# A change to a kernel

A Trainium2 kernel in raw Bass. Each change is traced through the code before it is run; then its result is given, and at the end why.

## The inputs

From the reference program:

~~~python
kernel_name = 'mk_prb_d2_jaxref_r4_6b225a'
~~~

The reference program's inputs, by name, type and shape:

~~~text
L0_attn_x: float32 [2, 2048, 256]
L0_attn_c_attn_w: float32 [256, 768]
L0_attn_c_attn_b: float32 [768]
L0_attn_c_proj_w: float32 [256, 256]
L0_attn_c_proj_b: float32 [256]
L0_ffn_ln_g: float32 [256]
L0_ffn_ln_b: float32 [256]
L0_ffn_abel_w: float32 [256, 256]
L0_ffn_abel_b: float32 [256]
L0_ffn_gate_w_moe: float32 [256, 8]
L0_ffn_gate_b_moe: float32 [8]
L0_ffn_w1: float32 [8, 256, 1024]
L0_ffn_b1: float32 [8, 1024]
L0_ffn_w2: float32 [8, 1024, 256]
L0_ffn_b2: float32 [8, 256]
L0_ffn_gens: float32 [3, 256, 256]
L0_ffn_mix_w: float32 [512, 1]
L0_ffn_mix_b: float32 [1]
L1_attn_in_proj_w: float32 [1024, 256]
L1_attn_conv_w: float32 [512, 1, 4]
L1_attn_conv_b: float32 [512]
L1_attn_x_proj_w: float32 [48, 512]
L1_attn_dt_proj_w: float32 [512, 16]
L1_attn_dt_proj_b: float32 [512]
L1_attn_A_log: float32 [512, 16]
L1_attn_D: float32 [512]
L1_attn_out_proj_w: float32 [256, 512]
L1_ffn_weight: float32 [256, 256]
L1_ffn_alpha: float32 [1]
L1_ffn_bias: float32 [256]
~~~

## The kernel

This version passes the check below. Parts that the changes do not touch are left out, as marked.

~~~python
# ... lines 1 to 3 stand in the diff
F32 = mybir.dt.float32
BF16 = mybir.dt.bfloat16
I32 = mybir.dt.int32
ALU = mybir.AluOpType
ACT = mybir.ActivationFunctionType
AX = mybir.AxisListType
ds = bass.ds
P = 128
B, S, D = 2, 2048, 256
T = B * S
NT = T // P
KD = D // P
H, HS = 16, 16
# ... lines 17 to 19 left out
NROT = 3
EPS = 1e-5
CH = 512
TPC = CH // P
NC = T // CH
CPB = S // CH
QT = S // P
HG = 4
NG = B * H // HG
GPB = NG // B
GR = HG * HS
AG = D + E
QPART = (0, 0, 1, 0, 2, 1)
KPART = (0, 1, 0, 2, 0, 1)
# ... lines 34 to 38 left out
KI = INNER // P
NS = 16
# ... lines 41 to 48 left out
SPLIT = 8
TWICE = 2
DEEP = 3
class Chain:
    def __init__(self, eng, sem):
        self.eng, self.sem, self.base, self.turn, self.n = eng, sem, 0, 0, 0
# ... lines 55 to 59 left out
    def mark(self, ins):
        ins.then_inc(self.sem, 1)
        self.n += 1
        return self.base + self.turn + self.n
    def link(self, ins):
        self.eng.wait_ge(self.sem, self.mark(ins))
    def straight(self):
        self.base, self.n = self.base + self.n, 0
    def settle(self):
        self.eng.wait_ge(self.sem, self.base + self.turn + self.n)
# ... lines 70 to 88 left out
def period_plan(with_exp, with_max):
    out, m, late = [], 0, []
    for n in range(NE if with_exp else 0):
        out.append(("score", n))
        if n % HG == HG - 1 and n > HG:
            step = n // HG - 1
# ... lines 95 to 112 left out
UNITS = KI * 8
def unit_of(k):
    n, u = divmod(k, UNITS)
    return n, n % 2, u // 8, u % 8 // 2, u % 2
def job_table():
# ... lines 118 to 128 left out
    number, bank, before, last = {}, {}, {}, {}
    for i, (job, b) in enumerate(out):
        number[job], bank[job], before[job] = i, b, last.get(b, -1) + 1
# ... lines 132 to 139 stand in the diff
        ctx.enter_context(nc.allow_non_contiguous_dma(reason="vectors of a few hundred elements"))
        def sb(name, shape, dt=F32, at=ctx):
            return at.enter_context(nc.sbuf_tensor(name, shape, dt))
        def sem(name):
            return ctx.enter_context(nc.semaphore(name))
        def dram(name, shape, dt=F32):
            return nc.dram_tensor(name, shape, dt, kind="Internal").ap()
        def row(t):
            return t.rearrange("(a n) -> a n", a=1)
        def cols(t):
            return t.rearrange("(k p) -> p k", p=P)
# ... lines 151 to 154 left out
        qk_d = dram("qk_parts", [3, 2, NG * GR, S], BF16)
        v_d = dram("v_rows", [T, D])
        xr_d = dram("residual_rows", [T, D])
        ab_d = dram("abel_rows", [T, D])
        at_d = dram("attn_rows", [T, D])
        max_d = dram("max_rows", [CPB, 3, HG * CH], BF16)
        x1_d = dram("x1_rows", [T, D])
        x2_d = dram("x2_rows", [T, D])
# ... lines 163 to 168 stand in the diff
        inw = sb("inw", [P, KD, 2 * INNER])
        cw = sb("cw", [P, KI, TAPS])
        cb = sb("cb", [P, KI])
        xpw = sb("xpw", [P, KI, NX])
        dtw = sb("dtw", [2 * NS + RANK, INNER])
        dtb = sb("dtb", [P, KI])
        A = sb("A", [P, KI, NS])
# ... lines 176 to 182 left out
        slot = sb("slot", [P, NT, TOPK], I32, at=m0)
# ... lines 184 to 227 left out
        X, XN = (X0, X1), (XN0, XN1)
# ... lines 229 to 298 left out
        tsum = sb("tsum", [P, 8], at=m3)
        m3.close()
        m0.close()
# ... lines 302 to 312 stand in the diff
        xs = sb("xs", [P, 2, KI, CH])
        zs = sb("zs", [P, 2, KI, CH])
        dt = sb("dt", [P, 2, KI, CH])
        dtx = sb("dtx", [P, 2, KI, CH])
        te = sb("te", [P, KI, CH])
        tl = sb("tl", [P, KI, CH])
# ... lines 319 to 321 left out
        dA = sb("dA", [P, ARING, 2, CH])
        hh = sb("hh", [P, HRING, 2, CH])
# ... lines 324 to 343 left out
        s_qk = [[sem(f"s_qk{i}{j}") for j in range(2)] for i in range(2)]
# ... lines 345 to 349 left out
        s_mn, s_mr, s_mrow = sem("s_mn"), sem("s_mr"), [sem(f"s_mrow{i}") for i in range(CPB)]
# ... lines 351 to 359 left out
        s_x1c, s_x1e, s_x1r, s_x1n, s_x1t, s_x1T, s_x1d = (sem(n) for n in ("s_x1c", "s_x1e", "s_x1r", "s_x1n", "s_x1t", "s_x1T", "s_x1d"))
        s_x1b, s_co = sem("s_x1b"), [sem(f"s_co{i}") for i in range(2)]
        s_lw, s_xin, s_xo, s_od = sem("s_lw"), [sem(f"s_xin{i}") for i in range(2)], sem("s_xo"), sem("s_od")
# ... lines 363 to 370 stand in the diff
            eng.wait_ge(s_phase, 5 * k)
        def alone(eng):
            eng.sem_inc(s_alone, 1)
# ... lines 374 to 376 left out
        def _(sp):
            sp.dma_start(X0[:, :, :], x_t[:, 0:NT // 2, :]).then_inc(s_x[0], 16)
            sp.sem_inc(s_x2d, 16)
            sp.sem_inc(s_sent, 1)
            sp.sem_inc(s_qd, 64)
            sp.sem_inc(s_vd, 16)
            sp.sem_inc(s_ad, 16)
            sp.sem_inc(s_aod, 16)
            sp.dma_start(wqkv[:, :, :], fat(aw)).then_inc(s_w, 16)
            sp.dma_start(bqk[:, :], cols(ab[0:2 * D])).then_inc(s_w, 16)
            sp.dma_start(bvb[:, 0, :], row(ab[2 * D:3 * D]).broadcast_to([P, D])).then_inc(s_w, 16)
            sp.dma_start(wag[:, :, 0:D], fat(abel_w)).then_inc(s_w, 16)
            sp.dma_start(wag[:, :, D:AG], fat(gate_w)).then_inc(s_w, 16)
            sp.dma_start(lng[:, 0, :], cols(ln_g)).then_inc(s_w, 16)
            sp.dma_start(lng[:, 1, :], cols(ln_b)).then_inc(s_w, 16)
            sp.dma_start(bpj[:, 0, :], row(pb).broadcast_to([P, D])).then_inc(s_w, 16)
            sp.dma_start(mixw[:, :, :], mix_w.rearrange("(a k n) c -> a k (n c)", a=1, k=2).broadcast_to([P, 2, D])).then_inc(s_w, 16)
            sp.dma_start(mixb[:, :], row(mix_b).broadcast_to([P, 1])).then_inc(s_w, 16)
# ... lines 395 to 401 left out
            def load_stack(g, par, w, part):
                half = slice(part * (S // 2), (part + 1) * (S // 2))
                for c in range(len(QPART)):
                    src = qk_d[(QPART, KPART)[w][c], w, ds(g * GR, GR), half].rearrange("(h d) t -> d h t", h=HG)
                    sp.dma_start((qs, ks)[w][par][c * HS:(c + 1) * HS, :, half], src).then_inc(s_qk[par][part], 16)
# ... lines 407 to 443 left out
            def store_max(g, par, qc):
# ... lines 445 to 447 left out
                sp.dma_start(qs[par][ROWS:FULL, :, qc * CH:(qc + 1) * CH],
                             max_d[qc].rearrange("a (h n) -> a h n", h=HG)).then_inc(s_mrow[qc], 16)
# ... lines 450 to 452 left out
            def period(g, par, plan, base, more, stack):
# ... lines 454 to 457 left out
                for r, u in enumerate(ring_of(plan)):
# ... lines 459 to 471 left out
            sp.dma_start(tw[:, :, :], fat(tern_wt)).then_inc(s_tw, 16)
            sp.dma_start(alph[:, :], row(alpha).broadcast_to([P, 1])).then_inc(s_tw, 16)
# ... lines 474 to 480 stand in the diff
            for c in range(NBLK // 8):
                sp.dma_start(rows(xs_d)[:, c * 8:(c + 1) * 8, :], zero[:, :, :].broadcast_to([P, 8, D])).then_inc(s_zd, 16)
# ... lines 483 to 487 left out
            with sp.Fori(0, NG // 2 - 1) as i:
# ... lines 489 to 491 left out
            period(NG - 2, 0, FULL_PLAN, NM + (NG - 2) * NR, True, False)
            period(NG - 1, 1, LAST_PLAN, NM + (NG - 1) * NR, False, False)
            sp.wait_ge(s_aod, 16 * (NG * CPB + 1))
# ... lines 495 to 498 left out
            sp.dma_start(b2b[:, :, :], b2.rearrange("(a e) n -> a e n", a=1).broadcast_to([P, E, D])).then_inc(s_b, 16)
# ... lines 500 to 504 left out
            sp.sem_inc(s_ys[0], 16)
            sp.sem_inc(s_ys[1], 16)
# ... lines 507 to 526 left out
            def load_chunk(c):
                for k, src in enumerate((rows(at_d), rows(ab_d), rows(xr_d))):
                    sp.dma_start(inx[:, c % DEEP, k, :, :], src[:, c * TPC:(c + 1) * TPC, :]).then_inc(s_ci[c % DEEP], 16)
# ... lines 530 to 548 left out
                sp.wait_ge(s_co[a], 16 * (NC // 2))
            sp.wait_ge(s_x1d, 16 * NC)
# ... lines 551 to 570 stand in the diff
            po = Chain(pool, c_pool)
            pool.memset(bag[:, 0, :], 0.0).then_inc(s_zero, 1)
            pool.memset(ones_b[:, :], 1.0).then_inc(s_const, 1)
            po.mark(pool.memset(idf[:, :], 0.0))
            po.mark(pool.memset(idb[:, :], 0.0))
            po.mark(pool.memset(mask_q[:, :], 0.0))
            po.mark(pool.memset(kid[:, :, :, :], 0.0))
            pool.memset(ones_r[:, :], 1.0).then_inc(s_const, 1)
            pool.memset(ones_s[:, :], 1.0).then_inc(s_const, 1)
            po.settle()
# ... lines 581 to 594 left out
            pool.sem_inc(s_pos, 1)
            pool.wait_ge(s_w, 10 * 16)
            for n in range(NC):
# ... lines 598 to 601 left out
                pool.tensor_tensor(xr, xr, bpj[:, :, :].broadcast_to(BIG), ALU.add).then_inc(s_xr, 1)
                pool.wait_ge(s_ac, n + 2)
                pool.wait_ge(s_adot, n)
                pool.tensor_tensor(abm, ABc[:, :, :], mixw[:, 0:1, :].broadcast_to(BIG), ALU.mult).then_inc(s_abm, 1)
# ... lines 606 to 617 left out
            def scatter(c):
# ... lines 619 to 627 left out
                pool.sem_inc(s_sent, 1)
# ... lines 629 to 651 left out
            pool.wait_ge(s_pv, (NG - 2) * STEPS + 2)
# ... lines 653 to 665 left out
            pool.sem_inc(s_bz, 1)
# ... lines 667 to 677 left out
            def biased(c):
# ... lines 679 to 681 left out
                pool.tensor_tensor(x1o[:, c % 2, :, :], x1c[:, :, :], tbb[:, :, :].broadcast_to(BIG), ALU.add).then_inc(s_x1b, 1)
# ... lines 683 to 687 left out
            for c in range(NC):
# ... lines 689 to 692 left out
                    gather(c + DEEP)
                if c + 2 < NC:
# ... lines 695 to 701 stand in the diff
            po.mark(pool.memset(fold[:, :, :], 1.0))
            po.settle()
            for j in range(4):
                po.link(pool.affine_select(out=pick8[:, :, :], in_=pick8[:, :, :], compare_op=ALU.not_equal, fill=1.0,
                                           base=-32 * j, pattern=[[-8, 4], [-1, 8], [0, NS]], channel_multiplier=1))
            po.link(pool.affine_select(out=pickBC[:, :, :], in_=pickBC[:, :, :], compare_op=ALU.not_equal, fill=1.0,
                                       base=0, pattern=[[-NS, 2], [0, 8], [-1, NS]], channel_multiplier=1))
            po.link(pool.affine_select(out=fold[:, :, :], in_=fold[:, :, :], compare_op=ALU.is_ge, fill=0.0,
                                       base=0, pattern=[[P, 4], [-NS, 32]], channel_multiplier=1))
# ... lines 711 to 735 stand in the diff
                    pool.wait_ge(s_xo, n * 16 + 16)
# ... lines 737 to 770 stand in the diff
            add(NC - 1, 1)
            stage_end(pool, 5)
        @block.scalar
        def _(act):
            ac = Chain(act, c_act)
# ... lines 776 to 782 left out
            act.sem_inc(s_ac, 1)
            act.sem_inc(s_qf, 2)
            def abel_gate(n):
                act.wait_ge(s_abm, n + 1)
                for t in range(TPC):
                    i = n * TPC + t
                    ins = act.activation(abm[:, t, :], abm[:, t, :], ACT.Copy, accum_out=adot[:, i:i + 1])
                ins.then_inc(s_adot, 1)
            def first_norm(n):
                act.wait_ge(s_var, 3 * (n // CPB) + 2)
                for t in range(TPC):
                    i = n * TPC + t
                    j = i % (NT // 2)
                    ins = act.activation(XN[n // CPB][:, j, :], X[n // CPB][:, j, :], ACT.Identity, bias=sm[:, 5, i:i + 1], scale=sm[:, 4, i:i + 1])
                ins.then_inc(s_xn, 1)
            def second_norm(n):
# ... lines 799 to 802 left out
                for t in range(TPC):
                    i = n * TPC + t
                    ins = act.activation(x2h[:, t, :], XN[n // CPB][:, i % (NT // 2), :], ACT.Copy, scale=sm[:, 10, i:i + 1])
                ins.then_inc(s_x2h, 1)
            first_norm(0)
            second_norm(0)
            for n in range(NC):
                act.wait_ge(s_tx, n + 1)
                act.wait_ge(s_vp, n + 1)
                act.activation(xTc[:, :, :], ps[:, 0:2, :], ACT.Copy).then_inc(s_xT, 1)
                for m in range(4):
                    act.wait_ge(s_qp, n * 4 + (m + 1))
                    act.wait_ge(s_q3, n * 4 + (m if m > 1 else 1))
                    act.activation(qf[:, m % 2, :], ps[:, 4 + m % 2, :], ACT.Identity, bias=bqk[:, m:m + 1]).then_inc(s_qf, 1)
# ... lines 817 to 830 left out
                if n == 2:
                    act.wait_ge(s_nrm, 3)
                    act.activation(gb[:, :, :, :], gt[:, :, :, :], ACT.Copy, scale=nrm[:, 1:2]).then_inc(s_scaled, 1)
                    act.activation(er[:, :, :, :], ga[:, :, :, :], ACT.Copy, scale=nrm[:, 1:2]).then_inc(s_scaled, 1)
            abel_gate(NC - 1)
            def horner(k):
                for g in range(NROT):
                    act.wait_ge(s_hor, (TAYLOR - k) * NROT + g + 1)
                    act.activation(er[:, g, :, :], ps[:, 4 + g, :].rearrange("p (k n) -> p k n", k=KD), ACT.Copy,
                                   scale=1.0 / k).then_inc(s_hev, 1)
            horner(TAYLOR)
            act.wait_ge(s_top, 1)
            act.activation(sm[:, 2, :], sm[:, 1, :], ACT.Exp).then_inc(s_tex, 1)
# ... lines 844 to 890 left out
            act.sem_inc(s_gelu, 2)
            def columns(i, par):
                act.wait_ge(s_tp, i + 1)
                act.wait_ge(s_hid, i + 1)
                for k in range(KD):
                    ins = act.activation(xgT[:, par, k, :], ps[:, 6, k * P:(k + 1) * P], ACT.Identity,
                                         bias=lng[:, 1, k:k + 1], scale=lng[:, 0, k:k + 1])
                ins.then_inc(s_xgT, 1)
# ... lines 899 to 916 left out
            def gate_exp(c):
                act.wait_ge(s_gz, c + 1)
                act.activation(ge[:, c % 2, :], gz[:, c % 2, 0, :], ACT.Exp, scale=-1.0).then_inc(s_ge, 1)
            def weighted(c):
# ... lines 921 to 923 left out
                for t in range(TPC):
                    ins = act.activation(mot[:, c % 2, t, :], yg[:, c % DEEP, t, 0, 0:D], ACT.Copy, scale=gw[:, c % 2, 0, t:t + 1])
                ins.then_inc(s_mo0, 1)
                act.wait_ge(s_ci[c % DEEP], c // DEEP * 48 + 48)
                for t in range(TPC):
                    ab = inx[:, c % DEEP, 1, t, :]
                    ins = act.activation(ab, ab, ACT.Copy, scale=gm[:, c % 2, t:t + 1])
                ins.then_inc(s_abg, 1)
            def front_columns(c):
# ... lines 933 to 935 left out
                act.activation(atT[:, :, :], ps[:, 0:2, :], ACT.Copy).then_inc(s_atT, 1)
                act.wait_ge(s_mop, c + 1)
                act.activation(moT[:, :, :], ps[:, 2:4, :], ACT.Copy).then_inc(s_moT, 1)
            def last_columns(c):
# ... lines 940 to 943 left out
                act.activation(x1T[:, :, :], ps[:, 6:8, :], ACT.Copy).then_inc(s_x1T, 1)
            def deviation_1(c):
                act.wait_ge(s_x1e, c + 1)
                ac.link(act.activation(x1l[:, :], x1e[:, :], ACT.Ln))
                act.activation(x1r[:, :], x1l[:, :], ACT.Exp, scale=-0.5).then_inc(s_x1r, 1)
# ... lines 949 to 962 left out
            last_columns(NC - 1)
            stage_end(act, 4)
# ... lines 965 to 970 stand in the diff
            def take_c(m, d):
                act.wait_ge(s_jfull, JOB[f"c{d}", m] + 1)
                if d == 0 and m > 1:
                    act.wait_ge(s_red, UNITS // 2 * (m - 1))
                act.activation(xs[:, m % 2, d, :], ps[:, BANK[f"c{d}", m], :], ACT.Identity, bias=cb[:, d:d + 1]).then_inc(s_jfree, 1)
            def silu_x(m):
                act.wait_ge(s_jfree, JOB["c3", m] + 1)
                act.activation(xs[:, m % 2, :, :], xs[:, m % 2, :, :], ACT.Silu).then_inc(s_xs, 1)
                act.preload_act_table_set(LOGEXP)
            def halo(m):
                act.wait_ge(s_none, 3)
                tail = none[:, :, :] if m % CPB == 0 else xraw[:, :, CH:]
                ac.link(act.activation(xraw[:, :, 0:TAPS - 1], tail, ACT.Copy))
            def take_xp(m):
                act.wait_ge(s_jfull, JOB["xp", m] + 1)
                act.activation(xps[:, :], ps[0:NX, BANK["xp", m], :], ACT.Copy).then_inc(s_jfree, 1)
            def take_dt(m, d):
                b = BANK[f"dt{d}", m]
                act.wait_ge(s_jfull, JOB[f"dt{d}", m] + 1)
# ... lines 990 to 1004 stand in the diff
                    act.wait_ge((s_Bu, s_Ch)[w], (2, 1)[w] * UNITS * (m - 1))
                act.activation((Bb, Cb)[w][:, m % 2, :], ps[:, BANK["BC"[w], m], :], ACT.Copy).then_inc(s_jfree, 1)
            def take_z(m, d):
                act.wait_ge(s_jfull, JOB[f"z{d}", m] + 1)
                act.activation(zs[:, m % 2, d, :], ps[:, BANK[f"z{d}", m], :], ACT.Copy).then_inc(s_jfree, 1)
            def silu_z(m):
                act.wait_ge(s_jfree, JOB["z3", m] + 1)
                act.activation(zs[:, m % 2, :, :], zs[:, m % 2, :, :], ACT.Silu).then_inc(s_zs, 1)
                act.preload_act_table_set(LOGEXP)
            def take_o(n, a):
                act.wait_ge(s_jfull, JOB[f"o{a}", n] + 1)
                if n:
# ... lines 1017 to 1026 stand in the diff
                take_c(0, d)
            silu_x(0)
            halo(1)
            take_xp(0)
# ... lines 1031 to 1054 stand in the diff
                    take_x(n + 1, (0, 1, 2, 4).index(u))
                if u in (6, 8, 10, 13):
                    take_c(n + 1, (6, 8, 10, 13).index(u))
# ... lines 1058 to 1063 left out
                if u == 20:
                    take_dt(n + 1, 0)
                if u in (21, 22):
# ... lines 1067 to 1074 stand in the diff
                    silu_z(n + 1)
            take_o(NC - 1, 0)
            take_o(NC - 1, 1)
            stage_end(act, 5)
        @block.vector
        def _(dve):
# ... lines 1081 to 1083 left out
            def moments(h):
                own, v = slice(h * (NT // 2), (h + 1) * (NT // 2)), half_rows(h)
                dve.wait_ge(s_x[h], 16)
                for i in range(NT // 2):
                    dv.mark(dve.bn_stats(st[:, h * (NT // 2) + i, :], X[h][:, i, :]))
                dv.settle()
# ... lines 1090 to 1111 left out
            dve.sem_inc(s_q3, 1)
            dve.sem_inc(s_vc, 1)
            dve.sem_inc(s_lc, 1)
# ... lines 1115 to 1122 left out
            def norm_scale():
# ... lines 1124 to 1129 left out
                dve.tensor_single_scalar(nrm[:, 1:2].bitcast(I32), nri[:, 3:4], 23, ALU.logical_shift_left).then_inc(s_nrm, 1)
# ... lines 1131 to 1311 left out
            def gate_out(c):
# ... lines 1313 to 1321 left out
                dve.sem_inc(s_gw, 1)
            def moe(c):
                dve.wait_ge(s_mo0, c + 1)
                for t in range(TPC):
                    m = mot[:, c % 2, t, :]
                    ins = dve.scalar_tensor_tensor(out=m, in0=yg[:, c % DEEP, t, 1, 0:D], scalar=gw[:, c % 2, 1, t:t + 1],
                                                   in1=m, op0=ALU.mult, op1=ALU.add)
                ins.then_inc(s_mo, 1)
# ... lines 1330 to 1344 left out
            def normed(c):
# ... lines 1346 to 1352 left out
                for t in range(TPC):
                    ins = dve.tensor_scalar(x1n[:, t, :], x1c[:, t, :], x1v[:, t, 0:1], x1q[:, t:t + 1], ALU.subtract, ALU.mult)
                    dv.mark(ins)
                dv.settle()
                dve.sem_inc(s_x1n, 1)
# ... lines 1358 to 1381 left out
            for d in range(KI):
                for j in range(TAPS):
                    dv.mark(dve.tensor_scalar(Cd[:, d, j, :], idf[:, :], cw[:, d, j:j + 1], None, ALU.mult))
            dv.settle()
            dve.sem_inc(s_wts, 1)
            dve.wait_ge(s_expA, 1)
            dve.wait_ge(s_pick8, 1)
# ... lines 1389 to 1410 stand in the diff
                if a == 0:
                    dve.wait_ge(s_dA, k + 1)
                    if k >= HRING:
                        dve.wait_ge(s_Ch, k - HRING + 1)
                    if n % CPB:
# ... lines 1416 to 1422 stand in the diff
            def gate_y(n, d):
# ... lines 1424 to 1440 stand in the diff
                    gate_y(n - 1, KI - 1)
                scan(k, 1)
            gate_y(NC - 1, KI - 1)
            stage_end(dve, 5)
        @block.tensor
        def _(pe):
            def mm(o, lhsT, rhs, start=True, stop=True, **kw):
                return pe.matmul(o, lhsT, rhs, start=start, stop=stop, **kw)
# ... lines 1449 to 1451 left out
            def norms():
                pe.wait_ge(s_nrm, 1)
                pe.wait_ge(s_qf, 2 * 4 + 2)
                for g in range(NROT + 1):
                    for k in range(KD):
                        last = mm(half(4 + g // 2, g % 2), ones_s[:, :], gb[:, min(g, NROT - 1), k, :], k == 0, k == KD - 1)
# ... lines 1458 to 1486 left out
            def first_square(g):
                pe.wait_ge(s_hev, (TAYLOR + 1) * NROT)
                pe.sem_inc(s_sqe, 2 * NROT)
# ... lines 1490 to 1511 left out
            pe.sem_inc(s_t2, 1)
            pe.sem_inc(s_vp, 1)
# ... lines 1514 to 1628 left out
            series = [(horner, (k, g)) for k in range(SPLIT - 1, 0, -1) for g in range(NROT)]
# ... lines 1630 to 1735 left out
            mm(ps[:, 3, 0:1], ones_s[:, :], tsum[:, 2:3]).then_inc(s_tern, 1)
# ... lines 1737 to 1755 left out
            def project_x(m, d):
                o = begin(f"x{d}", m)
                if d == 0:
                    pe.wait_ge(s_xin[m % 2], m // 2 * 16 + 16)
                for i in range(KD):
                    last = mm(o, inw[:, i, d * P:(d + 1) * P], xin[:, m % 2, i, :], i == 0, i == KD - 1)
                last.then_inc(s_jfull, 1)
            def conv(m, d, part):
                o = begin(f"c{d}", m)
                if part == 0:
                    pe.wait_ge(s_jfree, JOB[f"x{d}", m] + 1)
                for j in (2 * part, 2 * part + 1):
                    last = mm(o, Cd[:, d, j, :], xraw[:, d, j:j + CH], j == 0, j == TAPS - 1)
                if part == 1:
                    last.then_inc(s_jfull, 1)
            def project_xp(m, part):
                o = begin("xp", m)
                pe.wait_ge(s_xs, m + 1)
                for d in (2 * part, 2 * part + 1):
                    last = mm(o[0:NX, :], xpw[:, d, :], xs[:, m % 2, d, :], d == 0, d == KI - 1)
                if part == 1:
                    last.then_inc(s_jfull, 1)
            def project_dt(m, d):
                o = begin(f"dt{d}", m)
                pe.wait_ge(s_jfree, JOB["xp", m] + 1)
                mm(o, dtw[2 * NS:, d * P:(d + 1) * P], xps[2 * NS:, :], tile_position=(2 * NS, 0)).then_inc(s_jfull, 1)
            def spread_BC(m, w):
                o = begin("BC"[w], m)
                mm(o, pickBC[:, w, :], xps[0:2 * NS, :]).then_inc(s_jfull, 1)
            def project_z(m, d):
                o = begin(f"z{d}", m)
                for i in range(KD):
                    last = mm(o, inw[:, i, INNER + d * P:INNER + (d + 1) * P], xin[:, m % 2, i, :], i == 0, i == KD - 1)
                last.then_inc(s_jfull, 1)
            def output(n, a, t):
                begin(f"o{a}", n)
                pe.wait_ge(s_yz, n * KI + KI)
                o = half(BANK[f"o{a}", n], t)
                for d in range(KI):
# ... lines 1795 to 1817 stand in the diff
                if i == 0:
                    pe.wait_ge(s_yz, p // 4)
                    mm(ps[:, 6, :], Dd[:, d, :], xs[:, par, d, :], True, False)
                pe.wait_ge(s_Ch, 2 * p + 2)
                for j in range(4):
                    last = mm(ps[32 * j:32 * j + 32, 6, :], fold[:, i, :], Ch[:, (2 * p + j // 2) % 6, j % 2, :], False, i == 3,
                              tile_position=(0, 32 * j))
                last.then_inc(s_red, 1)
            for d in range(KI):
                project_x(0, d)
            pe.wait_ge(s_wts, 1)
            pe.wait_ge(s_none, 3)
# ... lines 1830 to 1839 left out
                project_dt(0, d)
            for d in range(KI):
# ... lines 1842 to 1873 stand in the diff
                if u in (12, 13):
                    conv(n + 1, 3, u - 12)
# ... lines 1876 to 1885 left out
            reduce(NC * UNITS // 2 - 1)
# ... lines 1887 to 1918 left out
~~~

## The check

Each version is built for the chip and then run in the instruction-level simulator with its race detector on. The run must end, and the outputs must be finite and agree with the reference within bounds. A version can fail by a data race, a semaphore race, a deadlock, NaN or inf, wrong values, a read of memory that it has not written, or a refusal by the build. The simulator fills memory that was never written with NaN and refuses most reads of bytes that still belong to an earlier tile.

## Change 1, to the kernel above

~~~diff
--- before.py
+++ after.py
@@ -1,3 +1,4 @@
+import math
 from contextlib import ExitStack
 import concourse.bass as bass
 from concourse import mybir
@@ -132,8 +133,9 @@
         last[b] = i
     return number, bank, before
 JOB, BANK, BEFORE = job_table()
-HRING, ARING = 4, 3
+HRING, ARING, AHEAD, XRING = 4, 5, 3, 3
 LOGEXP = "natural_log_exp_and_others"
+TURN = 6 * math.log(2.0)
 def build(nc, x, aw, ab, pw, pb, ln_g, ln_b, abel_w, abel_b, gate_w, gate_b, w1, b1, w2, b2, gens, gens_t,
           mix_w, mix_b, in_wt, conv_w, conv_b, xp_wt, dt_wt, dt_b, a_log, dd, out_wt, tern_wt, alpha, tern_b, out):
     with ExitStack() as ctx:
@@ -163,6 +165,7 @@
         xs_d = dram("expert_in", [NBLK * P, D])
         ys_d = dram("expert_out", [NBLK * P, YW])
         x1T_d = dram("x1_columns", [P, KD, T])
+        dt_d = dram("step_rows", [2, KI, 2, 4, 8, 2, CH])
         ps = ctx.enter_context(nc.psum_tensor("ps", [P, 8, 512], F32))
         idf = sb("idf", [P, P])
         ones_r = sb("ones_r", [1, P])
@@ -302,11 +305,10 @@
         pick8 = sb("pick8", [P, 4, P])
         pickBC = sb("pickBC", [2 * NS, 2, P])
         fold = sb("fold", [P, 4, 32])
-        WA = sb("WA", [P, KI * 4, P])
         Dd = sb("Dd", [P, KI, P])
         Cd = sb("Cd", [P, KI, TAPS, P])
         none = sb("none", [P, KI, TAPS - 1])
-        tiny = sb("tiny", [P, 1])
+        fix = sb("fix", [P, 8])
         hst = sb("hst", [P, KI * 4, 4])
         xin = sb("xin", [P, 2, KD, CH])
         xraw = sb("xraw", [P, KI, TAPS - 1 + CH])
@@ -363,8 +365,10 @@
         s_abs, s_tern = (sem(n) for n in ("s_abs", "s_tern"))
         s_pick8, s_expA, s_wts, s_none = (sem(n) for n in ("s_pick8", "s_expA", "s_wts", "s_none"))
         s_jfull, s_jfree = sem("s_jfull"), sem("s_jfree")
-        s_xs, s_zs, s_ln, s_poly, s_mask, s_sel, s_dt, s_dtx = (sem(n) for n in ("s_xs", "s_zs", "s_ln", "s_poly", "s_mask", "s_sel", "s_dt", "s_dtx"))
-        s_dtb, s_dxb, s_dA, s_Bu, s_h, s_hst, s_Ch, s_red, s_yz, s_sum = (sem(n) for n in ("s_dtb", "s_dxb", "s_dA", "s_Bu", "s_h", "s_hst", "s_Ch", "s_red", "s_yz", "s_sum"))
+        s_xs, s_zs, s_ln, s_dt, s_dtx = (sem(n) for n in ("s_xs", "s_zs", "s_ln", "s_dt", "s_dtx"))
+        s_dtr = [s_qk[0][0], s_qk[0][1], s_qk[1][0], s_qk[1][1], s_mrow[0]]
+        dtr_base = [16 * 2 * len(QPART) * NG // 2] * 4 + [16 * NG]
+        s_dst, s_dxb, s_dA, s_Bu, s_h, s_hst, s_Ch, s_red, s_yz, s_sum = (sem(n) for n in ("s_dst", "s_dxb", "s_dA", "s_Bu", "s_h", "s_hst", "s_Ch", "s_red", "s_yz", "s_sum"))
         block = ctx.enter_context(nc.Block())
         def stage_end(eng, k):
             eng.drain().then_inc(s_phase, 1)
@@ -474,7 +478,7 @@
             sp.dma_start(tbb[:, 0, :], row(tern_b).broadcast_to([P, D])).then_inc(s_tw, 16)
             sp.dma_start(wpj[:, :, :], fat(pw)).then_inc(s_tw, 16)
             for dst, src in ((inw[:, :, :], fat(in_wt)), (cw[:, :, :], conv_w.rearrange("(k p) a t -> p k (a t)", p=P)), (cb[:, :], cols(conv_b)), (xpw[:, :, :], fat(xp_wt)), (dtw[2 * NS:, :], dt_wt),
-                             (dtb[:, :], cols(dt_b)), (A[:, :, :], a_log.rearrange("(k p) n -> p k n", p=P)),
+                             (dtb[:, :], cols(dt_b)), (A[:, :, :], a_log.rearrange("(k g c) n -> (c n) k g", k=KI, c=8)),
                              (Dv[:, :], cols(dd)), (outw[:, :, :], fat(out_wt))):
                 sp.dma_start(dst, src).then_inc(s_lw, 16)
             sp.wait_ge(s_zero, 2)
@@ -551,20 +555,53 @@
             stage_end(sp, 4)
             def load_columns(n):
                 sp.dma_start(xin[:, n % 2, :, :], x1T_d[:, :, n * CH:(n + 1) * CH]).then_inc(s_xin[n % 2], 16)
-            def finish(n):
+            def store_step(m, d):
+                sp.wait_ge(s_dt, m * KI + d + 1)
+                for q in range(4):
+                    sp.dma_start(dt_d[m % 2, d, q // 2, :, :, q % 2, :].rearrange("i c t -> (i c) t"),
+                                 dt[32 * q:32 * q + 32, m % 2, d, :]).then_inc(s_dst, 16)
+            def spread_step(k):
+                n, par, d, i, hf = unit_of(k)
+                if k % 8 == 0:
+                    sp.wait_ge(s_dst, (n * KI + d + 1) * 64)
+                if k >= ARING:
+                    sp.wait_ge(s_h, k - ARING + 1)
+                src = dt_d[par, d, hf, i, :, :, :].rearrange("c a (o t) -> c o (a t)", o=1).broadcast_to([8, NS, 2 * CH])
+                sp.dma_start(dA[:, k % ARING, :, :].rearrange("p a t -> p (a t)"), src).then_inc(s_dtr[k % ARING], 16)
+            def load_rows_out(n):
+                if n:
+                    sp.wait_ge(s_od, n * 16)
                 sp.dma_start(xo[:, :, :], rows(x1_d)[:, n * TPC:(n + 1) * TPC, :]).then_inc(s_xo, 16)
+            def store_out(n):
                 sp.wait_ge(s_sum, 2 * n + 2)
                 sp.dma_start(out_t[:, n * TPC:(n + 1) * TPC, :], xo[:, :, :]).then_inc(s_od, 16)
-                sp.wait_ge(s_od, n * 16 + 16)
             load_columns(0)
             load_columns(1)
-            for n in range(2, NC):
-                sp.wait_ge(s_jfull, JOB["z3", n - 2] + 1)
-                load_columns(n)
-                if n > 2:
-                    finish(n - 3)
-            for n in range(NC - 3, NC):
-                finish(n)
+            store_step(0, 0)
+            for k in range(ARING):
+                spread_step(k)
+            for k in range(NC * UNITS):
+                n, u = divmod(k, UNITS)
+                sp.wait_ge(s_h, k + 1)
+                if n == 0 and u in (3, 9, 15):
+                    store_step(0, (3, 9, 15).index(u) + 1)
+                if n + 1 < NC and u in (26, 30):
+                    store_step(n + 1, (26, 30).index(u))
+                if n and u in (5, 12):
+                    store_step(n, (5, 12).index(u) + 2)
+                if k + ARING < NC * UNITS:
+                    spread_step(k + ARING)
+                if n + 2 < NC and u == 4:
+                    sp.wait_ge(s_jfull, JOB["z3", n] + 1)
+                    load_columns(n + 2)
+                if n > 1 and u == 2:
+                    store_out(n - 2)
+                if n and u == 6:
+                    load_rows_out(n - 1)
+            store_out(NC - 2)
+            load_rows_out(NC - 1)
+            store_out(NC - 1)
+            sp.wait_ge(s_od, NC * 16)
             stage_end(sp, 5)
         @block.gpsimd
         def _(pool):
@@ -695,7 +732,9 @@
                     base(c + 2)
             stage_end(pool, 4)
             pool.memset(none[:, :, :], 0.0).then_inc(s_none, 1)
-            pool.memset(tiny[:, :], 2.0 ** -6).then_inc(s_none, 1)
+            for i, value in enumerate((TURN, -TURN, -math.sqrt(3.0) / 4, 13.0 / 16, 0.0)):
+                po.link(pool.memset(fix[:, i:i + 1], value))
+            pool.sem_inc(s_none, 1)
             pool.memset(xraw[:, :, 0:TAPS - 1], 0.0).then_inc(s_none, 1)
             po.mark(pool.memset(pick8[:, :, :], 0.0))
             po.mark(pool.memset(pickBC[:, :, :], 0.0))
@@ -711,25 +750,19 @@
             po.link(pool.affine_select(out=fold[:, :, :], in_=fold[:, :, :], compare_op=ALU.is_ge, fill=0.0,
                                        base=NS - 1, pattern=[[-P, 4], [NS, 32]], channel_multiplier=-1))
             pool.sem_inc(s_pick8, 1)
-            def series(m, d, step):
-                p, t = dtx[:, m % 2, d, :], te[:, d, :]
+            def step_size(m, d, step):
+                par, b = m % 2, m * KI + d + 1
+                x, q = dt[:, par, d, :], dtx[:, par, d, :]
                 if step == 0:
-                    pool.wait_ge(s_ln, m * KI + d + 1)
-                    if m > 1:
-                        pool.wait_ge(s_dxb, UNITS * (m - 1))
-                    po.link(pool.tensor_scalar(p, t, 1.0 / 3, -0.5, ALU.mult, ALU.add))
-                    po.mark(pool.tensor_tensor(p, p, t, ALU.mult))
+                    pool.wait_ge(s_ln, b)
+                    po.mark(pool.tensor_tensor(x, x, tl[:, d, :], ALU.add))
+                    po.mark(pool.tensor_tensor(q, q, te[:, d, :], ALU.mult))
                 if step == 1:
                     po.settle()
-                    po.link(pool.tensor_scalar(p, p, 1.0, 1.0, ALU.mult, ALU.add))
-                    pool.tensor_tensor(p, p, t, ALU.mult).then_inc(s_poly, 1)
-            def step_size(m, d):
-                par, b = m % 2, m * KI + d + 1
-                pool.wait_ge(s_sel, b)
-                pool.tensor_tensor(dt[:, par, d, :], dt[:, par, d, :], tl[:, d, :], ALU.add).then_inc(s_dt, 1)
-                pool.wait_ge(s_dt, b)
-                pool.wait_ge(s_xs, m + 1)
-                pool.tensor_tensor(dtx[:, par, d, :], dt[:, par, d, :], xs[:, par, d, :], ALU.mult).then_inc(s_dtx, 1)
+                    pool.tensor_tensor(x, x, q, ALU.add).then_inc(s_dt, 1)
+                    pool.wait_ge(s_dt, b)
+                    pool.wait_ge(s_xs, m + 1)
+                    pool.tensor_tensor(q, x, xs[:, par, d, :], ALU.mult).then_inc(s_dtx, 1)
             def add(n, a):
                 pool.wait_ge(s_jfree, JOB[f"o{a}", n] + 1)
                 if a == 0:
@@ -737,34 +770,25 @@
                 o = xo[:, 2 * a:2 * a + 2, :].rearrange("p t n -> p (t n)")
                 pool.tensor_tensor(o, o, ob[:, a, :], ALU.add).then_inc(s_sum, 1)
             for step in range(2):
-                series(0, 0, step)
-            step_size(0, 0)
+                step_size(0, 0, step)
             for k in range(NC * UNITS):
                 n, par, d, i, hf = unit_of(k)
                 u = k % UNITS
                 pool.wait_ge(s_h, k + 1)
                 if n % CPB < CPB - 1:
                     pool.tensor_copy(hst[:, d * 4 + i, 2 * hf:2 * hf + 2], hh[:, k % HRING, :, CH - 1]).then_inc(s_hst, 1)
-                if n == 0 and u in (5, 9, 13):
-                    step_size(0, u // 4)
-                if n + 1 < NC and u == 28:
-                    step_size(n + 1, 0)
-                if n and u in (0, 4, 8):
-                    step_size(n, u // 4 + 1)
                 if u == 0:
                     pool.wait_ge(s_jfree, JOB["C", n] + 1)
                 if k >= 6:
                     pool.wait_ge(s_red, (k - 6) // 2 + 1)
                 pool.tensor_tensor(Ch[:, k % 6, :, :], hh[:, k % HRING, :, :], Cb[:, par:par + 1, :].broadcast_to([P, 2, CH]),
                                    ALU.mult).then_inc(s_Ch, 1)
-                if n == 0 and u in (0, 2, 4, 6, 8, 10):
-                    series(0, 1 + u // 4, u // 2 % 2)
+                if n == 0 and u in (2, 3, 7, 9, 13, 15):
+                    step_size(0, 1 + u // 6, u in (3, 9, 15))
                 if n + 1 < NC and u in (23, 25, 27, 29):
-                    series(n + 1, (u - 23) // 4, (u - 23) // 2 % 2)
-                if n + 1 < NC and u == 31:
-                    series(n + 1, 2, 0)
-                if n and u in (1, 3, 5):
-                    series(n, (2, 3, 3)[u // 2], (1, 0, 1)[u // 2])
+                    step_size(n + 1, (u - 23) // 4, (u - 23) // 2 % 2)
+                if n and u in (0, 4, 7, 9):
+                    step_size(n, 2 + u // 6, u in (4, 9))
                 if n and u in (17, 30):
                     add(n - 1, u // 30)
             add(NC - 1, 0)
@@ -965,6 +989,10 @@
             act.wait_ge(s_lw, 9 * 16)
             act.preload_act_table_set(LOGEXP)
             act.activation(A[:, :, :], A[:, :, :], ACT.Exp).then_inc(s_expA, 1)
+            act.wait_ge(s_none, 3)
+            ac.link(act.activation(fix[:, 6:7], fix[:, 4:5], ACT.Exp, bias=fix[:, 1:2]))
+            ac.link(act.activation(fix[:, 7:8], fix[:, 6:7], ACT.Ln, bias=1.0))
+            ac.link(act.activation(fix[:, 5:6], fix[:, 7:8], ACT.Copy, scale=-1.0))
             def take_x(m, d):
                 act.wait_ge(s_jfull, JOB[f"x{d}", m] + 1)
                 act.activation(xraw[:, d, TAPS - 1:], ps[:, BANK[f"x{d}", m], :], ACT.Copy).then_inc(s_jfree, 1)
@@ -990,15 +1018,30 @@
                 if m:
                     act.wait_ge(s_dtx, (m - 1) * KI + d + 1)
                 if d == 0 and m > 1:
-                    act.wait_ge(s_dtb, UNITS * (m - 1))
+                    act.wait_ge(s_dst, (m - 1) * (KI * 64))
                 ac.mark(act.activation(te[:, d, :], ps[:, b, :], ACT.Abs, bias=dtb[:, d:d + 1]))
                 act.activation(dt[:, m % 2, d, :], ps[:, b, :], ACT.Relu, bias=dtb[:, d:d + 1]).then_inc(s_jfree, 1)
                 ac.settle()
-                ac.link(act.activation(te[:, d, :], te[:, d, :], ACT.Exp, scale=-1.0))
-                act.activation(tl[:, d, :], te[:, d, :], ACT.Ln, bias=1.0).then_inc(s_ln, 1)
-            def mask(m, d):
-                act.wait_ge(s_poly, m * KI + d + 1)
-                act.activation(te[:, d, :], te[:, d, :], ACT.Relu, bias=tiny[:, 0:1], scale=-1.0).then_inc(s_mask, 1)
+            def below_above(m, d):
+                t, l = te[:, d, :], tl[:, d, :]
+                ac.mark(act.activation(l, t, ACT.Relu, bias=fix[:, 0:1], scale=-1.0))
+                ac.settle()
+                ac.mark(act.activation(t, t, ACT.Relu, bias=fix[:, 1:2]))
+                ac.settle()
+                ac.mark(act.activation(l, l, ACT.Exp, bias=fix[:, 1:2]))
+                ac.mark(act.activation(t, t, ACT.Exp, bias=fix[:, 1:2], scale=-1.0))
+                ac.settle()
+            def logarithm(m, d):
+                t, l, q = te[:, d, :], tl[:, d, :], dtx[:, m % 2, d, :]
+                if m > 1:
+                    act.wait_ge(s_dxb, UNITS * (m - 1))
+                ac.mark(act.activation(l, l, ACT.Ln, bias=1.0))
+                ac.mark(act.activation(q, t, ACT.Square, bias=fix[:, 2:3], scale=1.0 / math.sqrt(3.0)))
+                ac.settle()
+                ac.mark(act.activation(l, l, ACT.Identity, bias=fix[:, 5:6]))
+                ac.mark(act.activation(q, q, ACT.Identity, bias=fix[:, 3:4]))
+                ac.settle()
+                act.sem_inc(s_ln, 1)
             def take_BC(m, w):
                 act.wait_ge(s_jfull, JOB["BC"[w], m] + 1)
                 if m > 1:
@@ -1017,10 +1060,14 @@
                     act.wait_ge(s_sum, 2 * n + a - 1)
                 act.activation(ob[:, a, :], ps[:, BANK[f"o{a}", n], :], ACT.Copy).then_inc(s_jfree, 1)
             def decay(k):
-                act.wait_ge(s_dtb, k + 1)
-                if k >= ARING:
-                    act.wait_ge(s_h, k - ARING + 1)
-                act.activation(dA[:, k % ARING, :, :], ps[:, 0:2, :], ACT.Exp).then_inc(s_dA, 1)
+                n, par, d, i, hf = unit_of(k)
+                if k == 0:
+                    act.wait_ge(s_wts, 2)
+                act.wait_ge(s_dtr[k % ARING], dtr_base[k % ARING] + k // ARING * 16 + 16)
+                for a in range(2):
+                    g = 4 * (2 * hf + a) + i
+                    ins = act.activation(dA[:, k % ARING, a, :], dA[:, k % ARING, a, :], ACT.Exp, scale=A[:, d, g:g + 1])
+                ins.then_inc(s_dA, 1)
             for d in range(KI):
                 take_x(0, d)
             for d in range(KI):
@@ -1031,24 +1078,29 @@
             take_dt(0, 0)
             take_BC(0, 0)
             take_BC(0, 1)
+            below_above(0, 0)
+            logarithm(0, 0)
             for d in range(1, KI):
                 take_dt(0, d)
-            mask(0, 0)
             for d in range(KI):
                 take_z(0, d)
-            for k in range(ARING):
+            for k in range(AHEAD):
                 decay(k)
             silu_z(0)
             for k in range(NC * UNITS):
                 n, u = divmod(k, UNITS)
-                if k + ARING < NC * UNITS:
-                    decay(k + ARING)
+                if k + AHEAD < NC * UNITS:
+                    decay(k + AHEAD)
                 if n and u in (15, 27):
                     take_o(n - 1, u // 27)
-                if n == 0 and u in (3, 7, 11):
-                    mask(0, u // 4 + 1)
-                if n and u in (2, 6):
-                    mask(n, u // 4 + 2)
+                if n == 0 and u in (0, 4, 7):
+                    below_above(0, (0, 4, 7).index(u) + 1)
+                if n == 0 and u in (1, 5, 9):
+                    logarithm(0, (1, 5, 9).index(u) + 1)
+                if n and u == 3:
+                    below_above(n, 3)
+                if n and u == 5:
+                    logarithm(n, 3)
                 if n + 1 == NC:
                     continue
                 if u in (0, 1, 2, 4):
@@ -1067,8 +1119,10 @@
                     take_BC(n + 1, u - 21)
                 if u in (23, 24, 25):
                     take_dt(n + 1, u - 22)
-                if u in (26, 30):
-                    mask(n + 1, u // 4 - 6)
+                if u in (20, 24, 27):
+                    below_above(n + 1, (20, 24, 27).index(u))
+                if u in (21, 26, 29):
+                    logarithm(n + 1, (21, 26, 29).index(u))
                 if u in (28, 29, 30, 31):
                     take_z(n + 1, u - 28)
                 if u == 31:
@@ -1389,22 +1443,15 @@
             for d in range(KI):
                 dv.mark(dve.tensor_scalar(Dd[:, d, :], idf[:, :], Dv[:, d:d + 1], None, ALU.mult))
             dv.link(dve.tensor_scalar(A[:, :, :], A[:, :, :], -1.0, MASKED, ALU.mult, ALU.max))
-            for d in range(KI):
-                dv.mark(dve.tensor_tensor(WA[:, 4 * d:4 * d + 4, :].rearrange("p i (g n) -> p (i g) n", n=NS),
-                                          pick8[:, :, :].rearrange("p i (g n) -> p (i g) n", n=NS),
-                                          A[:, d:d + 1, :].broadcast_to([P, 32, NS]), ALU.mult))
             dv.settle()
             dve.sem_inc(s_wts, 1)
-            def select(m, d):
-                dve.wait_ge(s_mask, m * KI + d + 1)
-                dve.copy_predicated(tl[:, d, :], te[:, d, :].bitcast(I32), dtx[:, m % 2, d, :]).then_inc(s_sel, 1)
             def drive(k):
                 n, par, d, i, hf = unit_of(k)
                 if k % UNITS == 0:
                     dve.wait_ge(s_jfree, JOB["B", n] + 1)
                 dve.wait_ge(s_dxb, k + 1)
                 for a in range(2):
-                    b = ps[:, 2 + 2 * (k % 2) + a, :]
+                    b = ps[:, 2 * (k % XRING) + a, :]
                     dve.tensor_tensor(b, b, Bb[:, par, :], ALU.mult).then_inc(s_Bu, 1)
             def scan(k, a):
                 n, par, d, i, hf = unit_of(k)
@@ -1416,7 +1463,7 @@
                         dve.wait_ge(s_hst, (n - n // CPB - 1) * UNITS + k % UNITS + 1)
                 dve.wait_ge(s_Bu, 2 * k + a + 1)
                 start = hst[:, d * 4 + i, 2 * hf + a:2 * hf + a + 1] if n % CPB else 0.0
-                ins = dve.tensor_tensor_scan(hh[:, k % HRING, a, :], dA[:, k % ARING, a, :], ps[:, 2 + 2 * (k % 2) + a, :],
+                ins = dve.tensor_tensor_scan(hh[:, k % HRING, a, :], dA[:, k % ARING, a, :], ps[:, 2 * (k % XRING) + a, :],
                                              start, ALU.mult, ALU.add)
                 if a:
                     ins.then_inc(s_h, 1)
@@ -1424,17 +1471,10 @@
                 dve.wait_ge(s_red, (n * KI + d) * 4 + 4)
                 dve.wait_ge(s_zs, n + 1)
                 dve.tensor_tensor(zs[:, n % 2, d, :], ps[:, 6, :], zs[:, n % 2, d, :], ALU.mult).then_inc(s_yz, 1)
-            select(0, 0)
             for k in range(NC * UNITS):
                 n, u = divmod(k, UNITS)
                 drive(k)
                 scan(k, 0)
-                if n == 0 and u in (5, 9, 13):
-                    select(0, u // 4)
-                if n + 1 < NC and u == 28:
-                    select(n + 1, 0)
-                if n and u in (0, 4, 8):
-                    select(n, u // 4 + 1)
                 if u in (11, 19, 27):
                     gate_y(n, u // 8 - 1)
                 if n and u == 3:
@@ -1795,23 +1835,13 @@
                     last = mm(o, zs[:, n % 2, d, (2 * a + t) * P:(2 * a + t + 1) * P], outw[:, d, :], d == 0, d == KI - 1)
                 if t == 1:
                     last.then_inc(s_jfull, 1)
-            def spread_dt(k):
-                n, par, d, i, hf = unit_of(k)
-                if k % 8 == 0:
-                    pe.wait_ge(s_dt, n * KI + d + 1)
-                if k:
-                    pe.wait_ge(s_dA, k)
-                for a in range(2):
-                    r = 32 * (2 * hf + a)
-                    last = mm(ps[:, a, :], WA[r:r + 32, d * 4 + i, :], dt[r:r + 32, par, d, :], tile_position=(r, 0))
-                last.then_inc(s_dtb, 1)
             def spread_dtx(k):
                 n, par, d, i, hf = unit_of(k)
                 if k % 8 == 0:
                     pe.wait_ge(s_dtx, n * KI + d + 1)
                 for a in range(2):
                     r = 32 * (2 * hf + a)
-                    last = mm(ps[:, 2 + 2 * (k % 2) + a, :], pick8[r:r + 32, i, :], dtx[r:r + 32, par, d, :], tile_position=(r, 0))
+                    last = mm(ps[:, 2 * (k % XRING) + a, :], pick8[r:r + 32, i, :], dtx[r:r + 32, par, d, :], tile_position=(r, 0))
                 last.then_inc(s_dxb, 1)
             def reduce(p):
                 n, par, d, i, hf = unit_of(2 * p)
@@ -1842,32 +1872,21 @@
                 project_z(0, d)
             pe.wait_ge(s_wts, 2)
             pe.wait_ge(s_jfree, JOB["C", 0] + 1)
-            spread_dt(0)
-            spread_dtx(0)
-            spread_dt(1)
-            spread_dtx(1)
-            spread_dt(2)
+            for k in range(XRING):
+                spread_dtx(k)
             pe.wait_ge(s_jfree, JOB["z3", 0] + 1)
             for k in range(NC * UNITS):
                 n, u = divmod(k, UNITS)
                 pe.wait_ge(s_h, k + 1)
-                behind_silu = (n + 1 < NC and u == 15) or (n and u == 1)
-                if k + 2 < NC * UNITS:
-                    spread_dtx(k + 2)
-                if k + 3 < NC * UNITS and not behind_silu:
-                    spread_dt(k + 3)
+                if k + XRING < NC * UNITS:
+                    spread_dtx(k + XRING)
                 if k % 2 and k >= 3:
                     reduce((k - 3) // 2)
                 if n and u in (14, 15, 26, 27):
                     output(n - 1, u // 26, u % 2)
-                if behind_silu:
-                    if n + 1 < NC and u == 1:
-                        project_x(n + 1, 1)
-                    if k + 3 < NC * UNITS:
-                        spread_dt(k + 3)
                 if n + 1 == NC:
                     continue
-                if u in (0, 1, 2, 4) and not behind_silu:
+                if u in (0, 1, 2, 4):
                     project_x(n + 1, (0, 1, 2, 4).index(u))
                 if u in (5, 6, 7, 8, 9, 10):
                     conv(n + 1, (u - 5) // 2, (u - 5) % 2)
~~~

### Trace

1. Hunks in order.
- `import math`; `ARING` 3 to 5, new `AHEAD`=3, `XRING`=3, `TURN`.
- New DRAM `dt_d`; `WA` and `tiny` go, `fix` comes.
- Semaphores `s_poly`, `s_mask`, `s_sel`, `s_dtb` go; `s_dst` comes; `s_dtr` reuses four `s_qk` and `s_mrow[0]` with `dtr_base`.
- `A` is loaded as `(c n) k g`.
- SP: `store_step`, `spread_step`, and a unit loop with `load_rows_out` and `store_out`.
- Pool: constants in `fix`; `step_size` in two steps.
- ACT: `below_above`, `logarithm`, `decay` in place on `dA`.
- DVE: `WA` and `select` go; scan banks become `2*(k%XRING)+a`.
- PE: `spread_dt` goes; `spread_dtx` uses banks 0 to 5.

2. Layout. Row 32q+8i+c of `dt` goes to `dt_d[m%2, d, q//2, i, c, q%2]`. `spread_step` reads [8,2,CH] and repeats each c over 16 partitions, so partition 16c+n gets channel 32(2hf+a)+8i+c. `A[(c n), k, g]` holds channel 128k+8g+c, and `decay` uses `g = 4 * (2 * hf + a) + i`. Example: i=3, hf=1, a=1 gives g=15, channels 120 to 127; the same channels that `pick8` selects. Correct.

3. Is the DMA operand pair legal? The destination is [128,1024], the source [8,16,1024], 131072 elements each. The source step 0 is a broadcast, which the Trainium skill's DMA page allows for a source. On it, 8 and 128 as slowest dims give k=8 engines, yet the count still reaches 16. Whether the builder accepts unequal ranks is not shown; a small risk remains. The `A` load has a strided last dim: 128·4·16 elements, 8192 descriptors, 512 per engine on 16 engines, under 65,535.

4. Arithmetic. l = relu(TURN−t), then exp(l−TURN) = exp(−min(t,TURN)). The other is exp(−max(t,TURN)) = e. q = (e/√3−√3/4)² + 13/16 = e²/3 − e/2 + 1, since 3/16+13/16=1. Then q·e = e − e²/2 + e³/3, the log series for small e. `fix[5]` = −ln(1+exp(−TURN)) cancels the constant: for t above TURN, l is exactly that constant, built by the same functions. Below TURN, e=1/64 and the series supplies about ln(1+1/64), with error near e⁴/4. The sum is softplus. `fix` columns 0 to 4 are written by linked memsets before the `s_none` increment; ACT waits `s_none` 3, all three increments; columns 5 to 7 are linked. Closes.

5. Are the reused semaphores at the stated base? `load_stack` gives six increments of 16 for each w and part; two w over NG//2=4 groups per parity: 16·2·6·4=768, equal to `dtr_base`. `s_mrow[0]`: one per g, 16·8=128. The calls of `load_stack` are partly left out, so one call per (g, w, part) is read from the names. Within the phase, slot k%5 is reissued only after `s_h` reaches k−4, which follows ACT's wait on the previous count. Each crossing belongs to one DMA.

6. `s_dst`: four stores of 16 per step, waits in multiples of 64. Can a later store fill an earlier count? Stores in chunk 0 come at u=3, 9, 15, the waits at spreads 8, 16, 24 issued at u=3, 11, 19. Then store (1,0) at 26, spread 32 at 27; (1,1) at 30, spread 40 at next u=3; (1,2) at 5, wait at 11; (1,3) at 12, wait at 19. Every store is waited out before the next. ACT's `s_dst` wait of (m−1)·256 is therefore clean. `dt_d` parity reuse follows `s_h`, itself behind the reads. Closes.

7. `dA` ring: DMA k needs `s_h` k−4; `decay(k)` waits the DMA; scan waits `s_dA` k+1. `s_h` sits on the second scan; VectorE's queue is in order. `decay(0)` waits `s_wts` 2, after DVE has scaled `A`. Closes.

8. Scratch reuse. `te`, `tl`: `take_dt(m,d)` waits `s_dtx` for m−1, after pool read both. `dtx[m%2]` is written by `logarithm` after `s_dxb` ≥ 32(m−1), so PE has read m−2. `dt[m%2]` waits stores and, through `s_dtx`, pool. In-place ACT pairs are separated by `settle`. Pool step 1 settles the two marks first; q is rewritten only after `s_dt`. Closes.

9. Call indices. Pool chunk 0: u=2,3 give d=1; 7,9 d=2; 13,15 d=3. Later: 23,25 d=0; 27,29 d=1; then 0,4 d=2; 7,9 d=3. ACT logarithms come at 1,5,9, then 21,26,29 and 5. All precede their users.

10. Deadlock? SP at k=3 waits `s_dt` 2; pool u=3 needs ACT iteration 1, which needs `decay(4)` (issued at the start) and PE k=1. PE k=5 needs `s_dtx` 2, from pool u=3. SP u=26 needs pool u=25, which needs ACT u=21, whose `decay` at u+3=24 was issued at SP u=19. SP u=12 needs pool u=9, ACT u=5, `decay` of unit 8, issued at u=3. At u=30, pool u=29 needs ACT u=26 and DMA 29, issued at 24. No cycle appears.

11. Output rows. At chunk n, u=2 stores n−2 after `s_sum` 2(n−1), given by adds in chunk n−1 at 17 and 30; u=6 loads n−1 after `s_od` 16(n−1); pool adds at 17. The tail stores 6, loads 7, stores 7. `load_columns(n+2)` follows z3 of n. Closes.

12. PSUM. In steady state `spread_dtx(k+3)` refills the pair of k after `s_h` k+1; reduce stays in bank 6. Banks 0 to 5 are the same set as before. At the start the removed `mask(0,0)` followed `take_dt(0,1..3)` on ACT, so spreads implicitly came after those reads. Now `logarithm(0,0)` comes before them, so it no longer gives `spread_dtx(0)` that order. Do those jobs use banks 0 to 5? The job table is left out. PE still waits `s_jfree` for `JOB["C", 0] + 1`, which covers only jobs up to C; that explicit wait fits a table in which later jobs avoid the spread banks. The z jobs already had to avoid them, as `mask` preceded `take_z`. The dt banks stay unproved.

13. Space: `WA` frees 4·4·128·4 = 8192 bytes, two `dA` slots take 8192, `fix` adds 28. Effectively neutral. Semaphores decrease by three.

14. Weighing: no printed line gives a fault. The riskiest new access is `spread_dtx(0..2)` against dt1 to dt3, resting on the `C` wait and the hidden bank table; next the unequal-rank DMA. In the steady loop, the new `dA` writes are closed by `sp.wait_ge(s_h, k - ARING + 1)`. A pass is forecast.

Verdict before the run: it passes the check (chance of passing: 75 in 100).

### Result

The version passed the check. It also gave the right result on a Trainium2 chip.

## Why change 1 passed

A near version failed with a semaphore race:

~~~text
SemaphoreRace: SP (I-1050) waits for semaphore $243 s_dst >= 448, which can be met by SP (I-1021) (incremented it to 400), SP (I-1022) (incremented it to 416), SP (I-1023) (incremented it to 432), SP (I-1024) (incremented it to 448) and also by SP (I-1042) (incremented it to 464), SP (I-1043) (incremented it to 480), SP (I-1044) (incremented it to 496), SP (I-1045) (incremented it to 512): on hardware the wait may pass after either.
~~~

From that version to this one:

~~~diff
--- before.py
+++ after.py
@@ -588,6 +588,6 @@
                 if n + 1 < NC and u in (26, 30):
                     store_step(n + 1, (26, 30).index(u))
-                if n and u in (5, 10):
-                    store_step(n, (5, 10).index(u) + 2)
+                if n and u in (5, 12):
+                    store_step(n, (5, 12).index(u) + 2)
                 if k + ARING < NC * UNITS:
                     spread_step(k + ARING)
~~~

The easiest place to break was `s_dst`, one semaphore for every store. A wait stays clean only if each store it does not count is ordered after it, or after the increments that it counts.

`spread_step` waits when `k % 8 == 0`, and it runs five units ahead (`spread_step(k + ARING)`). For chunk 1, d=2 the wait is (1·4+2+1)·64 = 448, made at u=11, where k+5 is unit 16 of the chunk. `store_step(1, 3)` raises the count from 448 to 512.

`if n and u in (5, 12):` issues that store one unit after the wait. The near version's `(5, 10)` issued it one unit before. The message shows this exactly: I-1021 to I-1024 reach 448, and I-1042 to I-1045 go on to 512, while I-1050 waits for 448.

The deciding rule comes from the message: a wait that later increments can also meet may pass after either. The Trainium skill's DMA page ("DMA: Bandwidth & Descriptors") gives the mechanism: with two DMAs in flight on one semaphore, the later one's early engine completions can fill the count. Rows of `dt_d` could then be spread before they land. That harm on a chip was not run.

The other stores keep the same order: u=3, 9, 15 against waits at 3, 11, 19, with the store first at u=3; then 26 before 27, and 30 before the next u=3.

The trace in hindsight. The forecast was right. Step 6 decided it: "(1,2) at 5, wait at 11; (1,3) at 12, wait at 19" is the very order that the near version broke.



Step 5 rested on left-out calls of `load_stack` and `store_max`; its recounted bases, 768 and 128, agree with `dtr_base`, and the run accepted them. Step 12 rested on the left-out job table; the pass settles that the early `spread_dtx` calls do not collide with dt1 to dt3, though the banks remain unseen. The unequal ranks doubted in step 3 were accepted by the build, and the chip result was right.

To carry over. When several DMAs share one completion semaphore in a loop that runs ahead, list issues and waits in program order, and check that each DMA beyond a count that a wait names is ordered after that wait, or after the increments that the wait counts. Moving a store by two units can decide it.
